# Cross attention, causal self-attention and a top-2 mixture-of-experts layer with shared expert

A Trainium2 kernel in raw Bass, and a series of changes to it. Each change is traced through the code, then its result is given.

Each engine runs its own instruction stream, and semaphores alone order the streams. The attention part is a software pipeline over 16 halves of two tiles each, with eight slots per half: PE forms scores in `T_ps` and `M_ps`, ACT takes exponentials, DVE and Pool form the low parts of fp16 pairs, and the `MISC` products share two PSUM banks guarded by `bank_free`. Beside chosen halves (`PART_AT`) a part of the tiles is routed: PE issues `logits` and `ranks`, DVE picks experts, ACT computes the second gate weight, and Pool scatters token rows to `listed` by indirect DMA, paced by `SENT`. When `listed_done` shows all rows placed, SP fetches blocks of rows for the routed expert layers; PE, ACT and DVE run these and the shared expert's layers, which begin earlier, through rings of four buffers.

## The inputs

The reference program's inputs, by name, type and shape:

~~~text
x: float32 [64, 64, 128]
ctx_1024: float32 [64, 128, 128]
L0_xattn_Wq: float32 [128, 128]
L0_xattn_bq: float32 [128]
L0_xattn_Wk: float32 [128, 128]
L0_xattn_bk: float32 [128]
L0_xattn_Wv: float32 [128, 128]
L0_xattn_bv: float32 [128]
L0_xattn_Wo: float32 [128, 128]
L0_xattn_bo: float32 [128]
L0_xattn_gamma: float32 [128]
L0_xattn_beta: float32 [128]
L0_attn_Wq: float32 [128, 128]
L0_attn_bq: float32 [128]
L0_attn_Wk: float32 [128, 128]
L0_attn_bk: float32 [128]
L0_attn_Wv: float32 [128, 128]
L0_attn_bv: float32 [128]
L0_attn_Wo: float32 [128, 128]
L0_attn_bo: float32 [128]
L0_ffn_shared_w1: float32 [512, 128]
L0_ffn_shared_w2: float32 [128, 512]
L0_ffn_experts_w1: float32 [8, 512, 128]
L0_ffn_experts_w2: float32 [8, 128, 512]
L0_ffn_gate_w: float32 [8, 128]
~~~

## The kernel

This version passes the check below. Parts that the changes do not touch are left out, as marked.

~~~python
import numpy as np
import concourse.bass as bass
from concourse import mybir
from contextlib import ExitStack
F32 = mybir.dt.float32
F16 = mybir.dt.float16
BF16 = mybir.dt.bfloat16
U32 = mybir.dt.uint32
I32 = mybir.dt.int32
ALU = mybir.AluOpType
ACT = mybir.ActivationFunctionType
AX = mybir.AxisListType
B, S, SK, D = 64, 64, 128, 128
HEADS = 16
HD = D // HEADS
P = 128
EPS = 1e-5
E, HID = 8, 512
XSCALE = float(HD) ** -0.5
ASCALE = float(D) ** -0.5
MASKED = -1e30
CONSTS = 53
NT = B * S // P
HALVES = 16
PAIRS = 2
CB = 4
UNITS = 8
VW = 2 * HD + 1
NE = E + 1
CH = HID // P
RING = 4
FIRST = -3
HL = 2
ROWS_B = 2 * HL * HD
PAIR = HEADS // UNITS
GT = 4
FG = NT // GT
AHEAD = 3
EARLY = 2
BEFORE = 6
BT = 2
BR = BT * P
U_N = GT * P
BU = CH // 2
T = B * S
REGION = T + BR
ROW = D + 2
BLOCKS = -(-((2 * T + E * (BR - 1)) // BR) // 8) * 8
LB = 8
N0 = BEFORE * CH
N1 = N0 + BLOCKS * BU
NU = N1 + (FG - BEFORE) * CH
NOWHERE = 1 << 20
ROWS = ["xbq", "xbk", "xbv", "xbo", "abq", "abk", "abv", "abo", "gamma", "beta"]
MATS = ["xWq", "xWk", "xWv", "xWo", "aWq", "aWk", "aWv", "aWo"]
MISC = [("xnT", 0, 2, 0), ("lg", 0, 0, 0), ("qk", 0, -2, 1),
        ("v2", 1, -2, 0), ("s", 1, -2, 1),
        ("q", 2, 2, 0), ("oT", 2, -1, 1),
        ("ctxT", 3, 2, 0), ("y", 3, -1, 1),
        ("k", 4, 2, 0), ("rank", 4, 0, 0), ("pT", 4, -2, 1),
        ("v", 5, 1, 1), ("z", 5, -2, 0),
        ("x1T", 7, -1, 1)]
ONCE = ("lg", "rank")
GATE_STEPS = 9
PARTS = ((0, NT - 16), (NT - 16, NT - 8), (NT - 8, NT))
PART_AT = {HALVES - 5: 0, HALVES - 1: 1}
LAST = len(PARTS) - 1
LOOPED = 10
SENT = {HALVES - 5: (0, 0, 0, 0, 0, 0, 1, 1), HALVES - 4: (1,) * 8, HALVES - 3: (1,) * 8, HALVES - 2: (1,) * 8,
        HALVES - 1: (1, 1, 1, 1, 1, 1, 0, 0), HALVES: (2, 2, 2, 1, 0, 0, 3, 0), HALVES + 1: (0, 0, 3, 3, 0, 0, 0, 0)}
assert all(PARTS[part][1] <= 2 * (h - 3) and h >= LOOPED for h, part in PART_AT.items())
WEIGHTS_FROM = HALVES * 8 + 2
VALUES_AT = ((2,), (2,), (), (3, 2), (2,), (2,), (2,), (2,))
ON_POOL = (1, 4, 6)
WSCALE = 256.0
SLOT_OF = {n: s for n, s, _, _ in MISC}
def valid(h):
    return not isinstance(h, int) or 0 <= h < HALVES
def runs(name, h):
    return valid(h) and (name not in ONCE or isinstance(h, int) and h in PART_AT)
def need(eng, sem, value):
    if not isinstance(value, int) or value > 0:
        eng.wait_ge(sem, value)
def perceiver(nc, x, ctx, mats, rows, sw1, sw2, ew1, ew2, gate_w, out):
    es = ExitStack()
    with es:
        def sb(name, shape, dt=F32):
            return es.enter_context(nc.sbuf_tensor(name, shape, dt))
        def sem(name):
            return es.enter_context(nc.semaphore(name))
        attention = ExitStack()
        def asb(name, shape, dt=F32):
            return attention.enter_context(nc.sbuf_tensor(name, shape, dt))
        x_all = sb("x_all", [P, NT, D])
        x2T = sb("x2T", [P, HL, NT * P], F16)
        rows_of = sb("rows_of", [P, NT, 2, ROW])
        ident = sb("ident", [P, P])
        neg_ident = sb("neg_ident", [P, P], BF16)
        causal = sb("causal", [P, P])
        minus_half = sb("minus_half", [P, 2])
        eps2 = sb("eps2", [P, 2])
        scratch = sb("scratch", [P, 8])
        row_in = sb("row_in", [len(ROWS), D])
        vec = sb("vec", [P, len(ROWS) + E])
        bcast = sb("bcast", [P, 4, D])
        gate_in = sb("gate_in", [E, D])
        gateT = vec[:, len(ROWS):len(ROWS) + E]
        gate_hi = sb("gate_hi", [P, E], F16)
        gate_lo = sb("gate_lo", [P, E], F16)
        iota8 = sb("iota8", [P, E])
        before = sb("before", [P, P], F16)
        ones16 = sb("ones16", [P, P], F16)
        region = sb("region", [P, E])
        block_no = sb("block_no", [1, BLOCKS + 1])
        block_no_i = sb("block_no_i", [1, BLOCKS + 1], I32)
        fills = sb("fills", [1, T // BR])
        fills_i = sb("fills_i", [1, T // BR], I32)
        upto = sb("upto", [1, E, E])
        padding = sb("padding", [P, BT, ROW])
        wait_mark = sb("wait_mark", [P, 1])
# ... lines 121 to 125 left out
        W2_lo = sb("W2_lo", [P, NE * HID], F16)
        lg = sb("lg", [P, NT, E])
        top = sb("top", [P, NT, 8])
        idx = sb("idx", [P, NT, 8], U32)
        idxf = sb("idxf", [P, NT, 2])
        gates = sb("gates", [P, NT, 2])
        second_exp = sb("second_exp", [P, NT])
        chosen = [sb(f"chosen{n}", [P, NT, E], F16) for n in range(2)]
        either = sb("either", [P, NT, E], F16)
        row_at = sb("row_at", [P, NT, E])
        row_pick = sb("row_pick", [P, NT, E])
        row_f = sb("row_f", [P, NT, 2])
        row_no = sb("row_no", [P, 2, NT], U32)
        per_tile = sb("per_tile", [P, len(PARTS), E], F16)
        load = sb("load", [1, E])
        fill = sb("fill", [1, E, T // BR])
# ... lines 142 to 157 left out
        WT = asb("WT", [P, len(MATS), D])
# ... lines 159 to 175 left out
        OT = asb("OT", [P, 2 * P])
# ... lines 177 to 184 left out
        QT = asb("QT", [P, 2 * P])
        KT = asb("KT", [P, 2 * P])
# ... lines 187 to 202 left out
        listed = nc.dram_tensor("listed", (E * REGION + BR, ROW), F32).ap()
        results = nc.dram_tensor("results", (2 * T, D), F32).ap()
        q_rows = nc.dram_tensor("q_rows", (2, P, HL, CB * S), F16).ap()
        k_rows = nc.dram_tensor("k_rows", (2, HL, P, HL, CB * SK), F16).ap()
        bank = [es.enter_context(nc.psum_tensor(f"bank{n}", [P, 512], F32)) for n in range(8)]
        T_ps = bank[0:2]
        M_ps = bank[2:4]
        PV_ps = bank[4:6]
        X_ps = bank[6:8]
        XB = {n: X_ps[b] for n, _, _, b in MISC}
# ... lines 213 to 225 left out
        m_done, max_done = sem("m_done"), sem("max_done")
        t_done, exp_done = sem("t_done"), sem("exp_done")
        v_done, norm_done, norm_step = sem("v_done"), sem("norm_done"), sem("norm_step")
        p_hi_done, p_lo_dve, p_lo_pool = sem("p_hi_done"), sem("p_lo_dve"), sem("p_lo_pool")
        q_hi_ready, k_hi_ready, v_hi_ready = sem("q_hi_ready"), sem("k_hi_ready"), sem("v_hi_ready")
        q_written, k_written, stacked = sem("q_written"), sem("k_written"), sem("stacked")
        zeroed = sem("zeroed")
        LN = ["x", "y", "x1", "x2"]
        stat = {n: sem(f"stat_{n}") for n in LN}
# ... lines 235 to 258 left out
        def two_tiles(h):
            return slice(2 * h, 2 * h + 2) if isinstance(h, int) else bass.ds(h * 2, 2)
        def one_tile(h, t):
            return slice(2 * h + t, 2 * h + t + 1) if isinstance(h, int) else bass.ds(h * 2 + t, 1)
        def half_cols(h):
            return slice(2 * P * h, 2 * P * (h + 1)) if isinstance(h, int) else bass.ds(h * (2 * P), 2 * P)
# ... lines 265 to 274 left out
        def beside(h):
            return PART_AT.get(h) if isinstance(h, int) else None
        def weights_at(h, s):
            n = h * UNITS + s - WEIGHTS_FROM if isinstance(h, int) else -1
            slots = (HALVES + 2) * UNITS - WEIGHTS_FROM
            twice = 2 * NE - slots
            if not 0 <= n < slots:
                return range(0)
            n2 = n - (slots - twice)
            return range(n, n + 1) if n2 < 0 else range(slots - twice + 2 * n2, slots - twice + 2 * n2 + 2)
        def low_of(h, s):
            if s in ON_POOL:
                return p_lo_pool, h * len(ON_POOL) + ON_POOL.index(s) + 1
            others = [n for n in range(UNITS) if n not in ON_POOL]
            return p_lo_dve, h * len(others) + others.index(s) + 1
        def low_part(eng, h, s):
            eng.wait_ge(p_hi_done, UNITS * h + s + 1)
            need(eng, v_done, UNITS * h + s - 3)
            eng.tensor_tensor(p_lo[:, s % 4, :], p32[:, s % 2, :], p_hi[:, s % 4, :],
                              ALU.subtract).then_inc(low_of(h, s)[0], 1)
        def bank_free(eng, name, h):
            at = [n for n, *_ in MISC].index(name)
            own = MISC[at][3]
            for back in list(range(at - 1, -1, -1)) + list(range(len(MISC) - 1, at, -1)):
                n, _, rel, b = MISC[back]
                hh = h + rel - (1 if back > at else 0)
                if b == own and runs(n, hh):
                    eng.wait_ge(ev[n], PART_AT[hh] + 1 if n in ONCE else (hh + 1) * (2 if n == "z" else 1))
                    return
        def one(n):
            return slice(n, n + 1) if isinstance(n, int) else bass.ds(n, 1)
        @block.sync
        def _(sp):
            def load_mats(first, loaded_sem):
                for n in range(first, first + 4):
                    sp.dma_start(mat_in[:, n, :], mats[n]).then_inc(loaded_sem, 16)
            def load_x(h):
                tiles = two_tiles(h)
                need(sp, x_in, 16 * h)
                sp.dma_start(x_all[:, tiles, :], x_v[:, tiles, :]).then_inc(x_in, 16)
            def write_parts(h, r):
                sp.wait_ge(ev["q"], h + 1)
                sp.dma_start(q_rows[r], q_parts[:, :, :]).then_inc(q_written, 16)
                sp.wait_ge(ev["k"], h + 1)
                for part in range(HL):
                    sp.dma_start(k_rows[r, part],
                                 k_parts[:, part:part + 1, :].broadcast_to([P, HL, CB * SK])).then_inc(k_written, 16)
            def stack(h, r):
                sp.wait_ge(q_written, 16 * h + 16)
                sp.wait_ge(k_written, 32 * h + 32)
                need(sp, t_done, UNITS * (h - 1))
                if not isinstance(h, int) or h < 2:
                    sp.wait_ge(zeroed, 2)
                q_from = q_rows[r].rearrange("(h i) l (b q) -> b (i l) h q", i=HD, b=CB)
                k_from = k_rows[r].rearrange("a (h i) l (b k) -> a b (i l) h k", i=HD, b=CB)
# ... lines 330 to 334 left out
            def load_ctx(h, r):
                batches = slice(CB * h, CB * h + CB) if isinstance(h, int) else bass.ds(h * CB, CB)
                need(sp, mm["ctxT"], h - 1)
                need(sp, ctx_loaded, 16 * h)
                sp.dma_start(ctx_in[:, r, :, :],
                             ctx_v[:, batches, :]).then_inc(ctx_loaded, 16)
# ... lines 341 to 348 left out
            def load_weight(n):
                e = n // 2
                w = ((ew1, ew2)[n % 2][e] if e < E else (sw1, sw2)[n % 2])
                need(sp, wt_pe, n - 3)
                sp.dma_start(w_in[:, n % 4, :, :],
                             w.rearrange("(c p) d -> p c d", p=P) if n % 2 == 0 else w.rearrange("d (c h) -> d c h", h=P)
                             ).then_inc(w_loaded[n % 4], 16)
# ... lines 356 to 369 left out
            load_x(1)
            for h in range(HALVES):
                turn(h, h % 2)
            for n in range(4):
                load_weight(n)
            for h in range(HALVES - 2, HALVES + 3):
                for slot in range(UNITS):
                    if slot == 3:
# ... lines 378 to 389 left out
            sp.wait_ge(padded, 16 * (E + 1))
            sp.wait_ge(listed_done, 16 * 2 * NT)
            def fetch(i):
                for b in range(LB):
# ... lines 394 to 416 left out
        def _(pool):
# ... lines 418 to 430 left out
            def root(n, h):
                i = LN.index(n)
                pool.wait_ge(stat[n], h * 4 + 4)
                need(pool, normed[n], h * 2)
                pool.tensor_tensor(vpe[:, i, :], mv[:, i, :, 1], eps2[:, :], ALU.add).then_inc(vpe_done[n], 1)
                pool.wait_ge(vpe_done[n], h + 1)
                pool.tensor_tensor(rstd[:, i, :], vpe[:, i, :], minus_half[:, :], ALU.pow).then_inc(rstd_done[n], 1)
            def send(part, m):
                t0, t1 = PARTS[part]
                n, t = m // (t1 - t0), t0 + m % (t1 - t0)
                if m == 0:
                    pool.wait_ge(rows_copied, 16 * (t1 // 2))
                if t == t0:
                    pool.wait_ge(placed, 2 * part + 1 + n)
                pool.indirect_dma_start(out=listed[:, :], out_offset=bass.IndirectOffsetOnAxis(ap=row_no[:, n, t:t + 1], axis=0),
                                        in_=rows_of[:, t, n, :], in_offset=None).then_inc(listed_done, 16)
            sends = iter([(part, m) for part, (t0, t1) in enumerate(PARTS) for m in range(2 * (t1 - t0))])
            def send_next():
                send(*next(sends))
            def step(h, r):
                for s in range(UNITS):
                    for m in range(SENT[h][s] if isinstance(h, int) and h in SENT else 0):
                        send_next()
                    back, hb = (s - 1) % UNITS, h if s else h - 1
                    if back in ON_POOL and valid(hb):
                        low_part(pool, hb, back)
                    if s == 2 and valid(h + 3):
                        root("x", h + 3)
                    if s == 4 and valid(h - 1):
                        root("y", h - 1)
                        pool.wait_ge(normed["y"], (h - 1) * 2 + 2)
                        pool.tensor_tensor(yg[:, :, :], yn[:, :, :],
                                           bcast[:, 2:3, :].broadcast_to([P, 2, D]), ALU.mult).then_inc(yg_done, 1)
                        pool.wait_ge(yg_done, h)
                        pool.wait_ge(xb_done, h)
                        need(pool, x2_done, (h - 2) * 2)
                        need(pool, normed["x1"], (h - 2) * 2)
                        pool.tensor_tensor(x1[1 - r][:, :, :], yg[:, :, :], xb[:, :, :], ALU.add).then_inc(x1_done, 1)
                    if s == 5 and valid(h - 1):
                        root("x1", h - 1)
                        pool.wait_ge(x1_done, h)
                        pool.tensor_tensor(x1b[1 - r][:, :, :], x1[1 - r][:, :, :],
                                           bcast[:, 1:2, :].broadcast_to([P, 2, D]), ALU.add).then_inc(x1b_done, 1)
                    if s == 0 and valid(h - 3):
                        root("x2", h - 3)
                    if s == 7 and valid(h):
                        pool.wait_ge(x_in, (h + 1) * 16)
                        need(pool, x1_done, h)
                        pool.tensor_tensor(xb[:, :, :], x_all[:, two_tiles(h), :],
                                           bcast[:, 3:4, :].broadcast_to([P, 2, D]), ALU.add).then_inc(xb_done, 1)
            def setup():
                for r in range(2):
                    pool.memset(V_hi[r][:, :, :, 2 * HD:VW], 1.0).then_inc(consts_pool, 1)
                    pool.memset(V_lo[r][:, :, :, 2 * HD:VW], 0.0).then_inc(consts_pool, 1)
                for e in range(E):
                    pool.memset(iota8[:, e:e + 1], float(e)).then_inc(consts_pool, 1)
                    pool.memset(region[:, e:e + 1], float(e * REGION)).then_inc(consts_pool, 1)
                    pool.memset(upto[:, e, 0:e + 1], 1.0).then_inc(consts_pool, 1)
                    if e < E - 1:
                        pool.memset(upto[:, e, e + 1:E], 0.0).then_inc(consts_pool, 1)
                pool.memset(ones16[:, :], 1.0).then_inc(consts_pool, 1)
                pool.memset(padding[:, :, :], 0.0).then_inc(consts_pool, 1)
                pool.memset(before[:, :], 1.0).then_inc(consts_pool, 1)
                pool.iota(block_no_i[:, :], pattern=[[1, BLOCKS + 1]], base=0, channel_multiplier=0).then_inc(consts_pool, 1)
                pool.iota(fills_i[:, :], pattern=[[BR, T // BR]], base=0, channel_multiplier=0).then_inc(consts_pool, 1)
                for n in range(2):
                    pool.iota(rows_of[:, :, n, D:D + 1].bitcast(I32), pattern=[[P, NT], [0, 1]], base=n * T,
                              channel_multiplier=1).then_inc(consts_pool, 1)
                pool.wait_ge(consts_pool, CONSTS - 4)
                pool.affine_select(out=before[:, :], in_=before[:, :], compare_op=ALU.is_gt, fill=0.0, base=0,
                                   pattern=[[1, P]], channel_multiplier=-1).then_inc(consts_pool, 1)
                pool.memset(padding[:, :, D:D + 1].bitcast(I32), NOWHERE).then_inc(consts_pool, 1)
                pool.tensor_copy(block_no[:, :], block_no_i[:, :]).then_inc(consts_pool, 1)
                pool.tensor_copy(fills[:, :], fills_i[:, :]).then_inc(consts_pool, 1)
                pool.wait_ge(setup_dve, 2)
            pool.wait_ge(consts_pool, 7)
            most_steps(pool, step, setup)
            step(HALVES + 2, 0)
            for _ in range(2 * NT - sum(map(sum, SENT.values()))):
                send_next()
            def scatter(i):
                for b in range(LB):
# ... lines 513 to 528 left out
        def _(act):
# ... lines 530 to 533 left out
            act.wait_ge(setup_pe, 1)
            act.activation(WT[:, 0:4, :], T_ps[0][:, :], ACT.Copy).then_inc(setup_ev, 1)
            act.wait_ge(setup_pe, 2)
            act.activation(vec[:, :], T_ps[1][:, 0:len(ROWS) + E], ACT.Copy).then_inc(setup_ev, 1)
            act.wait_ge(setup_ev, 2)
            def setup():
                act.wait_ge(setup_pe, 3)
                act.activation(WT[:, 4:8, :], T_ps[0][:, :], ACT.Copy).then_inc(setup_ev, 1)
                act.wait_ge(setup_pe, 4)
                act.activation(bcast[:, :, :], T_ps[1][:, :], ACT.Copy).then_inc(setup_ev, 1)
            def col(name):
                n = ROWS.index(name)
                return vec[:, n:n + 1]
            def weights_hi(n):
                act.wait_ge(wt_pe, n + 1)
                dst = (W1_hi, W2_hi)[n % 2]
                act.activation(dst[:, n // 2 * HID:n // 2 * HID + HID], W_ps[n % 4][:, :], ACT.Copy, scale=WSCALE).then_inc(wt_hi, 1)
            def second_weight(part):
                tiles = slice(*PARTS[part])
                act.wait_ge(gate_step, GATE_STEPS * part + 1)
                act.activation(second_exp[:, tiles], gates[:, tiles, 0], ACT.Exp).then_inc(gate_exp, 1)
            def evacuate(name, h, dst, src, func=ACT.Copy, **kw):
                act.wait_ge(mm[name], h + 1)
                act.activation(dst, src, func, **kw).then_inc(ev[name], 1)
            def step(h, r):
                f, a, b, c, d = h + 2, h + 1, h - 1, h - 2, h - 3
                for s in range(UNITS):
                    u = UNITS * h + s
                    if valid(h):
                        act.wait_ge(t_done, u + 1)
                        hl, sl = (h, s - 2) if s > 1 else (h - 1, s + UNITS - 2)
                        if valid(hl):
                            act.wait_ge(*low_of(hl, sl))
                        act.activation(p32[:, s % 2, :], T_ps[s % 2][:, :], ACT.Exp,
                                       scale=XSCALE).then_inc(exp_done, 1)
                    if valid(h):
                        act.wait_ge(exp_done, u + 1)
                        need(act, v_done, u - 3)
                        act.activation(p_hi[:, s % 4, :], p32[:, s % 2, :], ACT.Copy).then_inc(p_hi_done, 1)
# ... lines 573 to 615 left out
                    if s == 7 and valid(b):
                        need(act, mm["v2"], b)
                        evacuate("x1T", b, x1T_sb[:, :], XB["x1T"][:, 0:2 * P])
                    if beside(h) is not None and s == 2:
                        second_weight(beside(h))
                    for n in weights_at(h, s):
                        weights_hi(n)
            def unit(n, k):
                act.wait_ge(u_done, n + 1)
                need(act, hlo_done, n - RING + 1)
                act.activation(h32[k % RING][:, :], U_ps[k % RING][:, :], ACT.Silu, scale=1.0 / WSCALE).then_inc(silu_done, 1)
                act.wait_ge(silu_done, n + 1)
                need(act, d_done, n - RING + 1)
                act.activation(h_hi[k % RING][:, :], h32[k % RING][:, :], ACT.Copy).then_inc(hhi_done, 1)
            def routed(i, end):
                for b in range(LB):
                    for q in range(BU):
                        unit(i * (LB * BU) + N0 + b * BU + q, b * BU + q)
            most_steps(act, step, setup)
            for n in range(EARLY * CH):
                unit(n, n)
            step(HALVES + 2, 0)
            second_weight(LAST)
            for n in range(EARLY * CH, N0):
                unit(n, n)
            routed(0, False)
            with act.Fori(1, BLOCKS // LB - 1) as i:
                routed(i, False)
            routed(BLOCKS // LB - 1, True)
            for n in range(N1, NU):
                unit(n, n)
        @block.vector
        def _(dve):
            for r in range(2):
                dve.memset(Qs[r][:, :, :, :], 0.0).then_inc(zeroed, 1)
            dve.wait_ge(consts_pool, 4)
            dve.tensor_scalar(neg_ident[:, :], ident[:, :], -1.0, None, ALU.mult).then_inc(setup_dve, 1)
            def setup():
                dve.wait_ge(consts_pool, CONSTS)
                dve.wait_ge(setup_ev, 2)
                dve.tensor_scalar(gate_hi[:, :], gateT, WSCALE, None, ALU.mult).then_inc(gate_split, 1)
                dve.wait_ge(gate_split, 1)
                dve.scalar_tensor_tensor(gate_lo[:, :], gateT, WSCALE, gate_hi[:, :], ALU.mult, ALU.subtract).then_inc(gate_split, 1)
                dve.wait_ge(setup_ev, 4)
                dve.wait_ge(setup_pe, 5)
                dve.tensor_tensor(bcast[:, 0:2, :], bcast[:, 0:2, :],
                                  PV_ps[0][:, 0:2 * D].rearrange("p (n d) -> p n d", d=D), ALU.add).then_inc(setup_dve, 1)
                dve.tensor_copy(WT[:, MATS.index("aWv"), :], PV_ps[0][:, 2 * D:3 * D]).then_inc(setup_dve, 1)
            def statistics(n, h, src):
                i = LN.index(n)
                need(dve, normed[n], h * 2)
                dve.memset(scratch[:, 2 * i:2 * i + 1], 0.0)
                for t in range(2):
                    dve.bn_stats(st[:, i, t, :], src[:, t, :]).then_inc(stat[n], 1)
                dve.wait_ge(stat[n], h * 4 + 2)
                dve.memset(scratch[:, 2 * i + 1:2 * i + 2], 0.0)
                for t in range(2):
                    dve.bn_aggr(mv[:, i, t, :], st[:, i, t, :]).then_inc(stat[n], 1)
            def normalise(n, h, src, dst):
                i = LN.index(n)
                dve.wait_ge(rstd_done[n], h + 1)
                dve.wait_ge(stat[n], h * 4 + 4)
                for t in range(2):
                    dve.tensor_scalar(dst[:, t, :], src[:, t, :], mv[:, i, t, 0:1], rstd[:, i, t:t + 1],
                                      ALU.subtract, ALU.mult).then_inc(normed[n], 1)
            def weights_lo(n):
                dve.wait_ge(wt_hi, n + 1)
                part = slice(n // 2 * HID, n // 2 * HID + HID)
                dve.scalar_tensor_tensor((W1_lo, W2_lo)[n % 2][:, part], W_ps[n % 4][:, :], WSCALE, (W1_hi, W2_hi)[n % 2][:, part],
                                         ALU.mult, ALU.subtract).then_inc(wt_lo, 1)
            def route(part, stage):
                t0, t1 = PARTS[part]
                nt = t1 - t0
                tiles = slice(t0, t1)
# ... lines 690 to 727 left out
                if stage == 5:
# ... lines 729 to 731 left out
                    if part == LAST:
                        dve.tensor_copy(load[:, :], R_ps[0:1, NT * E:NT * E + E]).then_inc(table, 1)
                    dve.wait_ge(ev["rank"], part + 1)
                    for n in range(2):
# ... lines 736 to 754 left out
            def step(h, r):
                f, a, b, c, d = h + 2, h + 1, h - 1, h - 2, h - 3
                for s in range(UNITS):
# ... lines 758 to 766 left out
                    back, hb = (s - 1) % UNITS, h if s else h - 1
                    if back not in ON_POOL and valid(hb):
                        low_part(dve, hb, back)
                    if s == 1 and valid(c):
# ... lines 771 to 846 left out
            def unit(n, k):
                dve.wait_ge(hhi_done, n + 1)
                need(dve, d_done, n - RING + 1)
                dve.tensor_tensor(h_lo[k % RING][:, :], h32[k % RING][:, :], h_hi[k % RING][:, :],
                                  ALU.subtract).then_inc(hlo_done, 1)
            def block_out(i, b):
                dve.wait_ge(d_done, i * (LB * BU) + N0 + b * BU + BU)
                need(dve, scattered[b % RING], i * (32 * LB // RING) + 32 * (b // RING))
                for t in range(BT):
                    last = dve.tensor_scalar(y_sb[b % RING][:, t, :], Y_ps[b % 2][:, t * D:t * D + D],
                                             row_info[b][:, t, 1:2], None, ALU.mult)
                last.then_inc(y_done, 1)
            def shared_out(g):
                dve.wait_ge(d_done, (g + 1) * CH if g < BEFORE else N1 + (g - BEFORE + 1) * CH)
                tiles = x_all[:, g * GT:g * GT + GT, :]
                dve.scalar_tensor_tensor(tiles, Y_ps[g % 2][:, :].rearrange("p (t d) -> p t d", d=D), 1.0 / WSCALE, tiles,
                                         ALU.mult, ALU.add).then_inc(y_done, 1)
# ... lines 864 to 883 left out
            def shared_before(first, end):
                for n in range(first, end):
                    unit(n, n)
                    if n % CH == 1 and n > 1:
                        shared_out(n // CH - 1)
# ... lines 889 to 940 left out
        def _(pe):
            pe.wait_ge(consts_pool, 4)
            pe.wait_ge(x_mats_in, 16 * 4)
            for m in range(4):
                last = pe.transpose(T_ps[0][:, m * P:m * P + P], mat_in[:, m, :], ident[:, :])
            last.then_inc(setup_pe, 1)
            pe.wait_ge(rows_in, 16 * len(ROWS))
            pe.wait_ge(gate_loaded, 16)
            nv = len(ROWS)
            pe.transpose(T_ps[1][:, 0:nv], row_in[:, :], ident[0:nv, 0:nv])
            pe.transpose(T_ps[1][:, nv:nv + E], gate_in[:, :], ident[0:E, 0:E]).then_inc(setup_pe, 1)
            def setup():
                pe.wait_ge(consts_pool, CONSTS)
                pe.wait_ge(a_mats_in, 16 * 4)
                pe.wait_ge(setup_ev, 1)
                for m in range(4):
                    last = pe.transpose(T_ps[0][:, m * P:m * P + P], mat_in[:, 4 + m, :], ident[:, :])
                last.then_inc(setup_pe, 1)
                pe.wait_ge(setup_ev, 2)
                for n, name in enumerate(("xbo", "abo", "gamma", "beta")):
                    r = ROWS.index(name)
                    last = pe.matmul(T_ps[1][:, n * D:n * D + D], ident[0:nv, r:r + 1].broadcast_to([nv, P]), row_in[:, :],
                                     start=True, stop=True)
                last.then_inc(setup_pe, 1)
                pe.wait_ge(setup_ev, 3)
                for n, (bv, wo) in enumerate((("xbv", "xWo"), ("abv", "aWo"))):
                    c = ROWS.index(bv)
                    last = pe.matmul(PV_ps[0][:, n * D:n * D + D], vec[:, c:c + 1].broadcast_to([P, P]),
                                     WT[:, MATS.index(wo), :], start=True, stop=True)
                last = pe.matmul(PV_ps[0][:, 2 * D:3 * D], mat_in[:, MATS.index("aWv"), :], W("aWo"), start=True, stop=True)
                last.then_inc(setup_pe, 1)
                pe.wait_ge(setup_ev, 4)
                pe.wait_ge(setup_dve, 3)
            def W(name):
                return WT[:, MATS.index(name), :]
            def shared_bank(name, h, ring):
                x = XB[name]
# ... lines 978 to 985 left out
                if name == "q":
                    pe.wait_ge(ev["xnT"], h + 1)
                    last = pe.matmul(x[:, 0:2 * P], W("xWq"), xnT_sb[:, :], start=True, stop=True)
                if name == "k":
                    pe.wait_ge(ev["ctxT"], h + 1)
                    last = pe.matmul(x[:, :], W("xWk"), cT[ring][:, :], start=True, stop=True)
                if name == "v":
                    for b in range(CB):
                        last = pe.matmul(x[:, b // 2 * 2 * D:(b // 2 + 1) * 2 * D].rearrange("p (h o d) -> p o h d", o=2, d=HD)[:, b % 2],
                                         cT[ring][:, b * SK:b * SK + SK], W("xWv").rearrange("p (h d) -> p h d", d=HD),
                                         start=True, stop=True)
                if name == "oT":
                    pe.wait_ge(norm_done, 2 * h + 2)
# ... lines 999 to 1001 left out
                if name == "y":
                    pe.wait_ge(ev["oT"], h + 1)
                    for t in range(2):
                        last = pe.matmul(x[:, t * D:t * D + D], OT[:, t * P:t * P + P], W("xWo"), start=True, stop=True)
                if name == "x1T":
                    pe.wait_ge(normed["x1"], 2 * h + 2)
                    for t in range(2):
                        last = pe.transpose(x[:, t * P:t * P + P], x1n[:, t, :], ident[:, :])
                if name == "qk":
                    pe.wait_ge(ev["x1T"], h + 1)
                    pe.matmul(x[:, 0:2 * P], W("aWq"), x1T_sb[:, :], start=True, stop=True)
                    last = pe.matmul(x[:, 2 * P:4 * P], W("aWk"), x1T_sb[:, :], start=True, stop=True)
                if name == "v2":
                    for t in range(2):
                        last = pe.matmul(x[:, t * D:t * D + D], x1T_sb[:, t * P:t * P + P], W("aWv"), start=True, stop=True)
                if name == "s":
                    pe.wait_ge(ev["qk"], h + 1)
                    for t in range(2):
                        last = pe.matmul(x[:, t * P:t * P + P], QT[:, t * P:t * P + P], KT[:, t * P:t * P + P],
                                         start=True, stop=True)
                if name == "pT":
                    pe.wait_ge(p2_done, 2 * h + 2)
                    for t in range(2):
                        last = pe.transpose(x[:, t * P:t * P + P], P2[:, t, :], ident[:, :])
                if name == "z":
                    pe.wait_ge(ev["pT"], h + 1)
                    pe.wait_ge(ev["v2"], h + 1)
                    for t in range(2):
                        last = pe.matmul(x[:, t * D:t * D + D], P2T[:, t * P:t * P + P], V2[:, t, :], start=True, stop=True)
                last.then_inc(mm[name], 1)
            def logits(part):
                for t in range(*PARTS[part]):
                    for n, (xx, g) in enumerate(((0, gate_hi), (0, gate_lo), (1, gate_hi))):
                        last = pe.matmul(G_ps[:, t * E:t * E + E], x2T[:, xx, t * P:t * P + P], g[:, :],
                                         start=(n == 0), stop=(n == 2))
                last.then_inc(mm["lg"], 1)
            def ranks(part):
                t0, t1 = PARTS[part]
                pe.wait_ge(picked, 2 * part + 2)
                pe.matmul(R_ps[:, t0 * E:t1 * E], before[:, :], either[:, t0:t1, :].rearrange("p t e -> p (t e)"),
                          start=True, stop=False)
                for t in range(t0, t1 - 1):
                    last = pe.matmul(R_ps[:, (t + 1) * E:t1 * E], ones16[:, :],
                                     either[:, t:t + 1, :].broadcast_to([P, t1 - 1 - t, E]), start=False,
                                     stop=(part == 0 and t == t1 - 2))
                for n in range(part):
                    last = pe.matmul(R_ps[:, t0 * E:t1 * E], ones16[:, :], per_tile[:, n:n + 1, :].broadcast_to([P, t1 - t0, E]),
                                     start=False, stop=(n == part - 1))
                if part == LAST:
                    for n in range(len(PARTS)):
                        last = pe.matmul(R_ps[:, NT * E:NT * E + E], ones16[:, :], per_tile[:, n, :],
                                         start=(n == 0), stop=(n == LAST))
                last.then_inc(mm["rank"], 1)
            def weights(n):
                pe.wait_ge(w_loaded[n % 4], 16 * (n // 4 + 1))
                need(pe, wt_lo, n - 3)
                if n < 4:
                    pe.wait_ge(max_done, UNITS * HALVES)
                    pe.wait_ge(norm_done, PAIRS * HALVES)
                for c in range(CH):
                    last = pe.transpose(W_ps[n % 4][:, c * P:c * P + P], w_in[:, n % 4, c, :], ident[:, :])
                last.then_inc(wt_pe, 1)
            def step(h, r):
                for s in range(UNITS):
                    u = UNITS * h + s
                    if valid(h):
                        pe.wait_ge(max_done, u + 1)
                        need(pe, exp_done, u - 1)
                        for n in range(2 * PAIR):
                            pe.matmul(T_ps[s % 2][:, n * P:n * P + P],
                                      m_bf[:, r * UNITS + s, n:n + 1].broadcast_to([P, P]), neg_ident[:, :],
                                      start=(n == 0), stop=False)
                        for n in range(PAIR):
                            hd = PAIR * s + n
                            last = pe.matmul(T_ps[s % 2][:, n * CB * S:n * CB * S + CB * S], Ks[r][:, hd, :],
                                             Qs[r][:, hd, :, :].rearrange("p b q -> p (b q)"),
                                             start=False, stop=(n == PAIR - 1))
                        last.then_inc(t_done, 1)
                    hm, unit_m = (h, s + 2) if s < UNITS - 2 else (h + 1, s + 2 - UNITS)
                    if valid(hm):
                        rm = r if unit_m == s + 2 else 1 - r
                        if unit_m == 0:
                            pe.wait_ge(stacked, 16 * 2 * HL * CB * (hm + 1))
                        need(pe, max_done, u + 1)
                        for n in range(PAIR):
                            hd = PAIR * unit_m + n
                            for p in range(PAIRS):
                                last = pe.matmul(M_ps[s % 2][:, (PAIRS * n + p) * P:(PAIRS * n + p) * P + P],
                                                 Qs[rm][:, hd, 2 * p:2 * p + 2, :].rearrange("p b q -> p (b q)"),
                                                 Ks[rm][:, hd, :], start=True, stop=True)
                        last.then_inc(m_done, 1)
                    for back in VALUES_AT[s]:
                        hv, sv = (h, s - back) if s >= back else (h - 1, s - back + UNITS)
                        if not valid(hv):
                            continue
                        rv = r if s >= back else 1 - r
                        pe.wait_ge(*low_of(hv, sv))
                        if sv == 0:
                            pe.wait_ge(ev["v"], hv + 1)
                            need(pe, norm_done, PAIRS * hv)
                        for n in range(PAIR):
                            hd = PAIR * sv + n
                            for p in range(PAIRS):
                                w0 = (PAIRS * n + p) * P
                                for m, (pp, vv) in enumerate(((p_hi, V_hi), (p_hi, V_lo), (p_lo, V_hi))):
                                    last = pe.matmul(PV_ps[p][:, hd * VW:hd * VW + VW], pp[:, sv % 4, w0:w0 + P],
                                                     vv[rv][:, p, hd, :], start=(m == 0), stop=(m == 2))
                        last.then_inc(v_done, 1)
                    for name, slot, rel, _ in MISC:
                        if slot == s and runs(name, h + rel):
                            bank_free(pe, name, h)
                            if name == "lg":
                                pe.wait_ge(gate_split, 2)
                                pe.wait_ge(x2T_in, 16 * PARTS[PART_AT[h]][1])
                                logits(PART_AT[h])
                            elif name == "rank":
                                ranks(PART_AT[h])
                            else:
                                shared_bank(name, h + rel, 1 - r if rel % 2 else r)
                    for n in weights_at(h, s):
                        weights(n)
            def up(n, k, w, xx, width):
                need(pe, silu_done, n - RING + 1)
                for c in range(U_N // width):
                    for m, (ww, part) in enumerate(((W1_hi, 0), (W1_hi, 1), (W1_lo, 0))):
                        last = pe.matmul(U_ps[k % RING][:, c * width:c * width + width], ww[:, w(c)], xx[part],
                                         start=(m == 0), stop=(m == 2))
                last.then_inc(u_done, 1)
# ... lines 1130 to 1141 left out
            def shared_up(n):
                g, c = (n // CH) if n < N0 else BEFORE + (n - N1) // CH, n % CH
                tokens = slice(g * GT * P, (g + 1) * GT * P)
                up(n, n, lambda _: slice(E * HID + c * P, E * HID + c * P + P), (x2T[:, 0, tokens], x2T[:, 1, tokens]), U_N)
            def shared_down(n):
                g, c = (n // CH) if n < N0 else BEFORE + (n - N1) // CH, n % CH
                if c == 0:
                    need(pe, y_done, g - 1 + (BLOCKS if n >= N1 else 0))
                down(n, n, lambda _: slice(E * HID + c * P, E * HID + c * P + P), Y_ps[g % 2], U_N, c == 0, c == CH - 1)
            def weights_of(j):
                return pe.value_load(w_col[0:1, one(j)], min_val=0, max_val=E * HID)
            def routed_up(i, b, q, col):
                if q == 0:
                    pe.wait_ge(loaded[b % LB], (i + b // LB) * 32 + 32)
                up(i * (LB * BU) + N0 + b * BU + q, b * BU + q, lambda c: bass.ds(col + (q * BU + c) * P, P),
                   (xT[b % LB][:, 0, :], xT[b % LB][:, 1, :]), BR)
            def routed_down(i, b, q, col):
                if q == 0:
                    pe.wait_ge(y_done, i * LB + BEFORE + b - 1)
                down(i * (LB * BU) + N0 + b * BU + q, b * BU + q, lambda c: bass.ds(col + (q * BU + c) * P, P),
                     Y_ps[b % 2], BR, q == 0, q == BU - 1)
            def routed(i, end):
                for m in range(LB * BU):
                    b, q = (m + AHEAD) // BU, (m + AHEAD) % BU
                    if q == 0 and not (end and b >= LB):
                        col[i * LB + b] = weights_of(i * LB + b)
                    if end and b >= LB:
# ... lines 1169 to 1185 left out
            most_steps(pe, step, setup)
            pe.wait_ge(exp_done, UNITS * HALVES)
            pe.wait_ge(wt_lo, 2 * NE)
            for n in range(AHEAD):
                shared_up(n)
            shared_before(0, EARLY * CH)
            step(HALVES + 2, 0)
            pe.wait_ge(x2T_in, 32 * HALVES)
            for name in ("x1T", "z"):
                pe.wait_ge(ev[name], HALVES)
            logits(LAST)
            ranks(LAST)
# ... lines 1198 to 1205 left out
_NAMES = {"xWq": "L0_xattn_Wq", "xWk": "L0_xattn_Wk", "xWv": "L0_xattn_Wv", "xWo": "L0_xattn_Wo",
# ... lines 1207 to 1210 left out
def kernel(**inputs):
# ... lines 1212 to 1215 left out
    for name, a in inputs.items():
        a = np.ascontiguousarray(a)
        arrays["in_" + name] = a
        aps[name] = nc.dram_tensor("in_" + name, a.shape, mybir.dt.from_np(a.dtype), kind="ExternalInput").ap()
    out = nc.dram_tensor("out_0", (B, S, D), F32, kind="ExternalOutput").ap()
# ... lines 1221 to 1226 left out
~~~

## The check

Each version is built for the chip and then run in the instruction-level simulator with its race detector on. The run must end, and the outputs must be finite and agree with the reference within bounds. A version can fail by a data race (a PSUM bank conflict among them), a semaphore race, a deadlock, NaN or inf, wrong values, a read of memory that it has not written, or a refusal by the build. The simulator fills memory that was never written with NaN and refuses most reads of bytes that still belong to an earlier tile.

## Change 1, to the kernel above

~~~diff
--- before.py
+++ after.py
@@ -62,22 +62,26 @@
         ("x1T", 7, -1, 1)]
 ONCE = ("lg", "rank")
 GATE_STEPS = 9
-PARTS = ((0, NT - 16), (NT - 16, NT - 8), (NT - 8, NT))
-PART_AT = {HALVES - 5: 0, HALVES - 1: 1}
+PARTS = ((0, NT - 16), (NT - 16, NT - 8), (NT - 8, NT - 4), (NT - 4, NT))
+PART_AT = {HALVES - 5: 0, HALVES - 1: 1, HALVES + 1: 2}
 LAST = len(PARTS) - 1
 LOOPED = 10
-SENT = {HALVES - 5: (0, 0, 0, 0, 0, 0, 1, 1), HALVES - 4: (1,) * 8, HALVES - 3: (1,) * 8, HALVES - 2: (1,) * 8,
-        HALVES - 1: (1, 1, 1, 1, 1, 1, 0, 0), HALVES: (2, 2, 2, 1, 0, 0, 3, 0), HALVES + 1: (0, 0, 3, 3, 0, 0, 0, 0)}
+SENT = {HALVES - 5: (0, 0, 0, 0, 0, 0, 2, 0), HALVES - 4: (1, 2, 0, 2, 0, 0, 2, 1), HALVES - 3: (1, 2, 0, 2, 0, 0, 2, 1),
+        HALVES - 2: (1, 2, 0, 2, 0, 0, 2, 1), HALVES - 1: (1, 2, 0, 2, 0, 0, 1, 0), HALVES: (2, 2, 2, 1, 1, 1, 3, 1), HALVES + 1: (1, 1, 1, 0, 0, 0, 2, 1),
+        HALVES + 2: (0, 5, 0, 0, 0, 0, 0, 0)}
 assert all(PARTS[part][1] <= 2 * (h - 3) and h >= LOOPED for h, part in PART_AT.items())
 WEIGHTS_FROM = HALVES * 8 + 2
 VALUES_AT = ((2,), (2,), (), (3, 2), (2,), (2,), (2,), (2,))
+KEEP_BUSY = {6: 2, 7: 2, 0: 2}
 ON_POOL = (1, 4, 6)
 WSCALE = 256.0
 SLOT_OF = {n: s for n, s, _, _ in MISC}
 def valid(h):
     return not isinstance(h, int) or 0 <= h < HALVES
 def runs(name, h):
-    return valid(h) and (name not in ONCE or isinstance(h, int) and h in PART_AT)
+    if name in ONCE:
+        return isinstance(h, int) and h in PART_AT
+    return valid(h)
 def need(eng, sem, value):
     if not isinstance(value, int) or value > 0:
         eng.wait_ge(sem, value)
@@ -96,6 +100,7 @@
         rows_of = sb("rows_of", [P, NT, 2, ROW])
         ident = sb("ident", [P, P])
         neg_ident = sb("neg_ident", [P, P], BF16)
+        busy = sb("busy", [P, 512], BF16)
         causal = sb("causal", [P, P])
         minus_half = sb("minus_half", [P, 2])
         eps2 = sb("eps2", [P, 2])
@@ -449,8 +454,6 @@
                 send(*next(sends))
             def step(h, r):
                 for s in range(UNITS):
-                    for m in range(SENT[h][s] if isinstance(h, int) and h in SENT else 0):
-                        send_next()
                     back, hb = (s - 1) % UNITS, h if s else h - 1
                     if back in ON_POOL and valid(hb):
                         low_part(pool, hb, back)
@@ -478,6 +481,8 @@
                         need(pool, x1_done, h)
                         pool.tensor_tensor(xb[:, :, :], x_all[:, two_tiles(h), :],
                                            bcast[:, 3:4, :].broadcast_to([P, 2, D]), ALU.add).then_inc(xb_done, 1)
+                    for m in range(SENT[h][s] if isinstance(h, int) and h in SENT else 0):
+                        send_next()
             def setup():
                 for r in range(2):
                     pool.memset(V_hi[r][:, :, :, 2 * HD:VW], 1.0).then_inc(consts_pool, 1)
@@ -649,6 +654,7 @@
             for r in range(2):
                 dve.memset(Qs[r][:, :, :, :], 0.0).then_inc(zeroed, 1)
             dve.wait_ge(consts_pool, 4)
+            dve.memset(busy[:, :], 0.0).then_inc(zeroed, 1)
             dve.tensor_scalar(neg_ident[:, :], ident[:, :], -1.0, None, ALU.mult).then_inc(setup_dve, 1)
             def setup():
                 dve.wait_ge(consts_pool, CONSTS)
@@ -1065,8 +1071,11 @@
                 for s in range(UNITS):
                     u = UNITS * h + s
                     if valid(h):
+                        need(pe, exp_done, u - 1)
+                        if s in KEEP_BUSY:
+                            for n in range(KEEP_BUSY[s]):
+                                pe.matmul(T_ps[s % 2][:, :], neg_ident[:, :], busy[:, :], start=True, stop=True)
                         pe.wait_ge(max_done, u + 1)
-                        need(pe, exp_done, u - 1)
                         for n in range(2 * PAIR):
                             pe.matmul(T_ps[s % 2][:, n * P:n * P + P],
                                       m_bf[:, r * UNITS + s, n:n + 1].broadcast_to([P, P]), neg_ident[:, :],
~~~

The change splits the routing into four `PARTS`, lets `runs` admit `lg` and `rank` at `HALVES + 1`, re-times the sends to each slot's end, and adds `KEEP_BUSY` matmuls on a zeroed `busy`. Two things are to be checked: whether every wait on `placed` in `send` can be met without Pool work queued behind it, and whether the added matmuls write `T_ps[s % 2]` only after its last read.

`sends` yields 32 entries for part 0, 16 for part 1 and 8 each for parts 2 and 3. `SENT` takes 32 through half 15, then 13, 6 and 5; the last 8 follow `step(HALVES + 2, 0)`. Parts 0, 1 and 2 start at half 11 slot 6, half 16 slot 0 and half 17 slot 6. PE's `ranks` stand earlier, at slot 4 of halves 11, 15 and 17, the last now admitted by `runs`. Their `logits` need x2 through halves 7, 11, 13 and, for part 3, 15. Pool's `root("x2", h - 3)` for these stands at slot 0 of steps 10, 14, 16 and 18, ahead of each part's sends.

Unit u writes `T_ps[s % 2]`, last read by ACT's Exp of unit u - 2. `need(pe, exp_done, u - 1)` now precedes the added matmuls and covers that Exp. At u = 0 the earlier readers are setup copies, awaited by `pe.wait_ge(setup_ev, 4)`. DVE, whose queue is strict FIFO, writes `busy` after both `Qs` memsets, so `zeroed` at 2 still means those two, and ahead of `neg_ident`; PE's setup waits for `setup_dve` at 3. Matmuls complete in program order, and `start=(n == 0)` makes the real products overwrite all 512 columns.

Verdict: it passes the check.

Result: the version passed the check.

## Change 2, to the kernel above

~~~diff
--- before.py
+++ after.py
@@ -62,12 +62,13 @@
         ("x1T", 7, -1, 1)]
 ONCE = ("lg", "rank")
 GATE_STEPS = 9
-PARTS = ((0, NT - 16), (NT - 16, NT - 8), (NT - 8, NT))
-PART_AT = {HALVES - 5: 0, HALVES - 1: 1}
+PARTS = ((0, NT - 16), (NT - 16, NT - 8), (NT - 8, NT - 4), (NT - 4, NT))
+PART_AT = {HALVES - 5: 0, HALVES - 1: 1, HALVES + 1: 2}
 LAST = len(PARTS) - 1
 LOOPED = 10
 SENT = {HALVES - 5: (0, 0, 0, 0, 0, 0, 1, 1), HALVES - 4: (1,) * 8, HALVES - 3: (1,) * 8, HALVES - 2: (1,) * 8,
-        HALVES - 1: (1, 1, 1, 1, 1, 1, 0, 0), HALVES: (2, 2, 2, 1, 0, 0, 3, 0), HALVES + 1: (0, 0, 3, 3, 0, 0, 0, 0)}
+        HALVES - 1: (1, 1, 1, 1, 1, 1, 0, 0), HALVES: (2, 2, 2, 1, 1, 1, 3, 1), HALVES + 1: (1, 1, 1, 0, 0, 0, 2, 1),
+        HALVES + 2: (0, 5, 0, 0, 0, 0, 0, 0)}
 assert all(PARTS[part][1] <= 2 * (h - 3) and h >= LOOPED for h, part in PART_AT.items())
 WEIGHTS_FROM = HALVES * 8 + 2
 VALUES_AT = ((2,), (2,), (), (3, 2), (2,), (2,), (2,), (2,))
~~~

The change splits the last routing part in two, giving four `PARTS`, places the third at `HALVES + 1` in `PART_AT`, and redistributes the last sends in `SENT`. Two things are to be checked: whether `runs` lets PE issue `logits` and `ranks` for every entry of `PART_AT`, and whether each `send` comes where its wait on `placed` can be met.

`runs` begins with `valid(h)`, and `valid(17)` tests `0 <= h < HALVES` with `HALVES` 16. `PART_AT` holds 11, 15 and 17, so PE issues `logits` and `ranks` in steps 11 and 15 only, and `mm["lg"]` stands at 2. Yet `beside(17)` is 2: ACT calls `second_weight(2)`, which wants `gate_step` at 19, and DVE's route of part 2 needs a third `mm["lg"]`. The only call left is `logits(LAST)`, after `step(HALVES + 2, 0)`.

PE cannot get there. In slot 4 of step 17, `pT` for half 15 makes `bank_free` wait for `ev["s"]` at 16, while DVE's turn at half 15 (`c` = 15) is held behind the route. DVE waits for PE and PE for DVE.

The sends count 32 for part 0 and 13 + 3 for part 1. Part 2's first, at half 17 slot 6, waits for `placed` at 5, which follows part 2's ranks. Pool's `root("x2", 15)` is queued behind it, and PE awaits `x2T_in` at 512 before `logits(LAST)`: a second circle, but PE stops at slot 4 first.

Verdict: it deadlocks.

Result: the version deadlocked.

~~~text
DeadlockException: Deadlock detected!
simulate(): machine quiescent with 13 timeline(s) still parked — deadlock:
  Core 0: DVE waits for PE, PE waits for DVE.
  The program has branches, so an instruction said to be still to come may never run.
  Core 0: DVE is stuck at I-6473 (TensorScalarPtr, kernel.py:695): mm_lg (Sem116) is 2 and must be >= 3. PE I-10805 (Matmult, kernel.py:1036) would add 1, but comes 196 instructions after I-10581, where PE is stuck.
  Core 0: PE is stuck at I-10581 (EventSemaphore, just before kernel.py:1026): ev_s (Sem134) is 15 and must be >= 16. DVE I-6483 (TensorTensor, kernel.py:774) would add 1, but comes 7 instructions after I-6473, where DVE is stuck.
  Core 0: SP is stuck at I-627 (EventSema
~~~

## Change 3, to the kernel above

~~~diff
--- before.py
+++ after.py
@@ -62,8 +62,8 @@
         ("x1T", 7, -1, 1)]
 ONCE = ("lg", "rank")
 GATE_STEPS = 9
-PARTS = ((0, NT - 16), (NT - 16, NT - 8), (NT - 8, NT))
-PART_AT = {HALVES - 5: 0, HALVES - 1: 1}
+PARTS = ((0, NT - 16), (NT - 16, NT - 8), (NT - 8, NT - 4), (NT - 4, NT))
+PART_AT = {HALVES - 5: 0, HALVES - 1: 1, HALVES + 1: 2}
 LAST = len(PARTS) - 1
 LOOPED = 10
 SENT = {HALVES - 5: (0, 0, 0, 0, 0, 0, 1, 1), HALVES - 4: (1,) * 8, HALVES - 3: (1,) * 8, HALVES - 2: (1,) * 8,
~~~

The change splits the last eight tiles of routing into two parts of four and enters the new third part in `PART_AT` at `HALVES + 1`, with `SENT` as before. Two things are to be checked: whether the sends left after `step(HALVES + 2, 0)` cover all tiles that `SENT` does not, and whether `mm["lg"]` and `mm["rank"]` are incremented once for each part.

`SENT` sums to 2 + 24 + 6 + 10 + 6 = 48, which is two sends for each of tiles 0 to 23, parts 0 and 1. The loop after `step(HALVES + 2, 0)` makes 64 - 48 = 16 calls, two for each of tiles 24 to 31. All tiles are covered.

`logits` adds one to `mm["lg"]` per call. For `lg` and `rank`, `runs` still demands `valid(h)`, which is false at 17, so steps give two calls and `logits(LAST)` a third: three for four parts. In step 17 `beside(h)` is nevertheless 2. DVE's route of part 2 needs `mm["lg"]` at 3 and finds 2, and ACT's `second_weight(2)` wants `gate_step` at 19, with 18 given by two parts.

`logits(LAST)` lies beyond step 17 on PE. There `pT` of half 15, slot 4, waits in `bank_free` for `ev["s"]` at 16, and DVE's turn at half 15 is stuck behind its route. Slot 5 is closed too: `weights(12)` needs `wt_lo` at 9, `weights_lo(8)` needs `wt_hi` at 9, and `weights_hi(8)` follows `second_weight(2)` on ACT. The circle cannot open.

Verdict: it deadlocks.

Result: the version deadlocked.

~~~text
DeadlockException: Deadlock detected!
simulate(): machine quiescent with 13 timeline(s) still parked — deadlock:
  Core 0: DVE waits for PE, PE waits for DVE.
  The program has branches, so an instruction said to be still to come may never run.
  Core 0: DVE is stuck at I-6473 (TensorScalarPtr, kernel.py:694): mm_lg (Sem116) is 2 and must be >= 3. PE I-10805 (Matmult, kernel.py:1035) would add 1, but comes 196 instructions after I-10581, where PE is stuck.
  Core 0: PE is stuck at I-10581 (EventSemaphore, just before kernel.py:1025): ev_s (Sem134) is 15 and must be >= 16. DVE I-6483 (TensorTensor, kernel.py:773) would add 1, but comes 7 instructions after I-6473, where DVE is stuck.
  Core 0: PL is stuck at I-2512 (EventS
~~~

## Change 4, on top of change 1

~~~diff
--- before.py
+++ after.py
@@ -481,8 +481,6 @@
                         need(pool, x1_done, h)
                         pool.tensor_tensor(xb[:, :, :], x_all[:, two_tiles(h), :],
                                            bcast[:, 3:4, :].broadcast_to([P, 2, D]), ALU.add).then_inc(xb_done, 1)
-                    for m in range(SENT[h][s] if isinstance(h, int) and h in SENT else 0):
-                        send_next()
             def setup():
                 for r in range(2):
                     pool.memset(V_hi[r][:, :, :, 2 * HD:VW], 1.0).then_inc(consts_pool, 1)
~~~

The change removes from Pool's `step` the loop that calls `send_next` as `SENT` lists, leaving the calls after `step(HALVES + 2, 0)`. Two things are to be checked: whether each indirect DMA is still preceded by the waits on `rows_copied` and `placed` that its part needs, and whether `send_next` is called often enough for `listed_done` to reach `16 * 2 * NT`.

The waits stand inside `send` itself. The calls that remain, after `step(HALVES + 2, 0)`, take the first entries of `sends`: part 0, n = 0, tiles from 0 up. The call with `m == 0` waits for `rows_copied` at 16 * (16 // 2) = 128 and, since `t == t0`, for `placed` at 1; the later ones follow it on Pool's stream. Every DMA that is issued has its waits ahead of it.

The number of those calls is `2 * NT - sum(map(sum, SENT.values()))`. `SENT` is unchanged and sums to 2 + 8 + 8 + 8 + 6 + 13 + 6 + 5 = 56, so there are 64 - 56 = 8 calls. The removed loop made the other 56 calls, and no line makes them now. Eight DMAs of 16 bring `listed_done` to 128, while SP waits at `sp.wait_ge(listed_done, 16 * 2 * NT)` for 1024.

SP's fetches lie behind that wait, so `routed_up` on PE never sees `loaded[b % LB]` at 32. `u_done` stays at `N0` = 24, ACT's `unit` waits for 25, and every stream behind it stands still.

Verdict: it deadlocks.

Result: the version deadlocked.

~~~text
DeadlockException: Deadlock detected!
simulate(): machine quiescent with 6 timeline(s) still parked — deadlock:
  The program has branches, so an instruction said to be still to come may never run.
  Core 0: SP is stuck at I-765 (TensorLoad, kernel.py:402): listed_done (Sem209) is 128 and must be >= 1024. Everything found on this core that adds to it has run; PL I-2391 (DMACopy, kernel.py:450) is the last in program order.
  Core 0: PE is stuck at I-10985 (EventSemaphore, just before kernel.py:1134): loaded0 (Sem210) is 0 and must be >= 32. SP I-779 (DmaTransposeAnt, kernel.py:403) would add 16, but comes 4 instructions after I-765, where SP is stuck; 9 more instructions would add to it.
[cut]
~~~

## Change 5, on top of change 1

~~~diff
--- before.py
+++ after.py
@@ -654,7 +654,6 @@
             for r in range(2):
                 dve.memset(Qs[r][:, :, :, :], 0.0).then_inc(zeroed, 1)
             dve.wait_ge(consts_pool, 4)
-            dve.memset(busy[:, :], 0.0).then_inc(zeroed, 1)
             dve.tensor_scalar(neg_ident[:, :], ident[:, :], -1.0, None, ALU.mult).then_inc(setup_dve, 1)
             def setup():
                 dve.wait_ge(consts_pool, CONSTS)
~~~

The change removes the vector engine's memset of `busy`, together with its increment of `zeroed`; the `KEEP_BUSY` matmuls on PE stay. Two things are to be checked: whether every byte of `busy` that those matmuls read has been written before they run, and whether `zeroed` still reaches each value waited for, with both `Qs` memsets finished by then.

`busy` is a [P, 512] SBUF tensor that three lines of the version it starts from name: its allocation, DVE's memset, and PE's `pe.matmul(T_ps[s % 2][:, :], neg_ident[:, :], busy[:, :], start=True, stop=True)`. The diff deletes the only writer. `KEEP_BUSY` lists slots 6, 7 and 0, so the first valid half issues two such matmuls at slot 0, with all 512 columns of `busy` as moving operand. They read bytes that nothing has written, and the simulator refuses the read.

`zeroed` now receives two increments, one per `dve.memset(Qs[r][:, :, :, :], 0.0)`, and `stack` waits with `sp.wait_ge(zeroed, 2)`. Two increments meet a wait for two, and both `Qs` memsets must have finished to give them. This place holds.

Only the rule on unwritten memory is broken. The four matmuls that follow cover 4 * 128 columns of the bank, and the first has `start=(n == 0)`; by the Trainium skill's page "PSUM — Partial Sum Buffer" that clears the bank's written-bits, so they overwrite whatever `busy` produced and a chip's results would not be harmed.

Verdict: it reads memory that it has not written, or goes out of bounds.

Result: the version read memory that it had not written, or went out of bounds.

~~~text
RuntimeError: Attempt to read data for sbuf tensor busy (id: 11) accessed memory that's uninitialized
~~~
